# A change to a kernel

A Trainium2 kernel in Tile for eight cores. Each change is traced through the code before it is run; then its result is given, and at the end why.

## The inputs

From the reference program:

~~~python
kernel_name = 'mk_adaln_d1_jaxref_r4_33bfbf'
~~~

The reference program's inputs, by name, type and shape, before any split over the cores:

~~~text
L0_attn_x: bfloat16 [2, 2048, 512]
L0_attn_w_qkv: bfloat16 [1536, 512]
L0_attn_w_swiglu: bfloat16 [4096, 512]
L0_attn_w_out: bfloat16 [512, 2048]
L0_ffn_gate_w: bfloat16 [512, 8]
L0_ffn_w1: bfloat16 [8, 512, 256]
L0_ffn_b1: bfloat16 [8, 256]
L0_ffn_w2: bfloat16 [8, 256, 512]
L0_ffn_b2: bfloat16 [8, 512]
L0_ffn_shared_w1: bfloat16 [512, 512]
L0_ffn_shared_b1: bfloat16 [512]
L0_ffn_shared_w2: bfloat16 [512, 512]
L0_ffn_shared_b2: bfloat16 [512]
L0_c: bfloat16 [2, 512]
L0_wmod: bfloat16 [512, 3072]
~~~

## The kernel

This version passes the check below. Lines that stand in the diff are not repeated here, as marked.

~~~python
import numpy as np
import concourse.bass as bass
import concourse.tile as tile
from concourse import mybir
from concourse.masks import make_identity
from concourse.libnrt import PhysicalAddress, get_dma_mask_from_physical, logical_to_physical_core_id
from contextlib import ExitStack
BF = mybir.dt.bfloat16
F32 = mybir.dt.float32
AF = mybir.ActivationFunctionType
OP = mybir.AluOpType
EPS = 1.1920929e-07
GROUPS = [list(range(8))]
ALL = ("core_a", "core_b", "hbm")
def input_shard_spec():
    return {
        "L0_attn_x": ("core_a", ("core_b", "hbm"), None),
        "L0_attn_w_swiglu": (ALL, None),
        "L0_attn_w_out": (None, ALL),
        "L0_wmod": (None, ALL),
    }
def kernel(tc, ins, outs):
    nc = tc.nc
    out = outs[0]
    x = ins["L0_attn_x"][:]
    c = ins["L0_c"][:]
    w_qkv = ins["L0_attn_w_qkv"][:]
    w_sw = ins["L0_attn_w_swiglu"][:]
    w_out = ins["L0_attn_w_out"][:]
    wmod = ins["L0_wmod"][:]
    gate_w = ins["L0_ffn_gate_w"][:]
    w1 = ins["L0_ffn_w1"][:]
    b1 = ins["L0_ffn_b1"][:]
    w2 = ins["L0_ffn_w2"][:]
    b2 = ins["L0_ffn_b2"][:]
    sw1 = ins["L0_ffn_shared_w1"][:]
# ... lines 37 to 43 stand in the diff
        for r in range(8):
# ... lines 45 to 51 stand in the diff
        cp = st.enter_context(tc.tile_pool(name="const", bufs=1))
# ... lines 53 to 77 stand in the diff
        make_identity(nc, ident[:])
        ones = cp.tile([128, 128], BF, name="ones")
# ... lines 80 to 85 stand in the diff
        nc.gpsimd.affine_select(out=tri[:], in_=ones[:], compare_op=OP.is_ge, fill=0.0,
                                base=0, pattern=[[1, 128]], channel_multiplier=-1)
        identf = cp.tile([128, 128], F32, name="identf")
        warm = mm_tile(name="warm")
        def warm_pe(n):
            for _ in range(n):
                nc.tensor.matmul(warm[:], lhsT=zeros[:, 0:128], rhs=zeros[:], start=True, stop=True)
        def rsqrt(dst, src):
# ... lines 94 to 103 stand in the diff
        wsT = [cp.tile([128, 8, 4, 128], BF, name=f"wsT{i}", tag=f"A{i}") for i in range(4)]
        my_wo = [cp.tile([128, 512], BF, name=f"my_wo{j}") for j in range(2)]
        woT = [cp.tile([128, 8, 512], BF, name=f"woT{j}") for j in range(2)]
        mine = cp.tile([128, 8], F32, name="mine")
        every = cp.tile([128, 8, 8], F32, name="every")
        def ln_stats(mv, src):
            bs = wp.tile([128, 6], F32, name="bs", bufs=4)
            nc.vector.bn_stats(out=bs[:], in_=src)
            nc.vector.bn_aggr(out=mv, in_=bs[:])
        def ln_apply(dst_bf, src, mv, rs):
            nc.vector.tensor_scalar(out=dst_bf, in0=src, scalar1=mv[:, 0:1], scalar2=rs, op0=OP.subtract, op1=OP.mult)
        def layernorm_tile(src, dst_bf):
            mv = wp.tile([128, 2], F32, name="mv", bufs=4)
            ln_stats(mv[:], src)
            rs = wp.tile([128, 1], F32, name="rs", bufs=4)
            nc.vector.tensor_scalar(out=rs[:], in0=mv[:, 1:2], scalar1=1e-5, scalar2=None, op0=OP.add)
            rsqrt(rs[:], rs[:])
# ... lines 121 to 280 stand in the diff
        qps = []
        def q_proj(t):
# ... lines 283 to 289 stand in the diff
            q_norm(t)
        def q_sigmoid(t):
            th = wp.tile([128, 512], F32, name="th", tag="f32t", bufs=3)
            nc.scalar.activation(th[:], qps[t][:], AF.Tanh, scale=qst[:, t:t + 1])
# ... lines 294 to 343 stand in the diff
        brow = cp.tile([20, 128], BF, name="brow")
# ... lines 345 to 353 stand in the diff
        def load_moe():
            for dst in (sws[0:1, 0, 0, 0:1], w1s[0:1, 0, 0, 0:1], w1s[0:1, 4, 0, 0:1], sws[0:1, 1, 0, 0:1], w2s[0:1, 0, 0, 0:1], w2s[0:1, 4, 0, 0:1]):
                nc.gpsimd.memset(dst, 0.0)
            nc.sync.dma_start(sws[:, 0, :, :], sw1.rearrange("(k p) h -> p k h", p=128))
            for e in range(0, 8, 4):
                nc.sync.dma_start(w1s[:, e:e + 4, :, :].rearrange("p e k h -> p (e k) h"), w1[e:e + 4].rearrange("e (k p) h -> p (e k) h", p=128))
            nc.sync.dma_start(sws[:, 1, :, :], sw2.rearrange("(k p) h -> p k h", p=128))
            for e in range(0, 8, 4):
                nc.sync.dma_start(w2s[:, e:e + 4, :, :].rearrange("p e k h -> p (e k) h"), w2[e:e + 4].rearrange("e (k p) h -> p (e k) h", p=128))
        yT = cp.tile([128, 4, 512], BF, name="yT", tag="E")
        crs = cp.tile([128, 8, 8], F32, name="crs")
        crb = cp.tile([128, 8], F32, name="crb")
        car = cp.tile([128, 4, 2, 4], F32, name="car")
        def carries():
            nc.vector.tensor_tensor(out=crs[:], in0=every[:], in1=ctab[:, 0:8].unsqueeze(2).to_broadcast([128, 8, 8]), op=OP.mult)
            nc.vector.tensor_reduce(out=crb[:], in_=crs[:].rearrange("p r f -> p f r"), axis=mybir.AxisListType.X, op=OP.add)
            nc.vector.tensor_tensor(out=car[:].rearrange("p t i b -> p t (i b)"), in0=pre[:].rearrange("p t i b -> p t (i b)"),
                                    in1=crb[:].unsqueeze(1).to_broadcast([128, 4, 8]), op=OP.add)
        def cum(src, t):
            ps = mm_tile((128, 4, 128), name="cum")
# ... lines 374 to 404 stand in the diff
            for i in range(4):
                gps = mm_tile((128, 4, 128), name="gps2")
                ups = mm_tile((128, 4, 128), name="ups")
                for g0, ps in ((4, gps), (0, ups)):
                    for r in range(4):
                        for k in range(4):
                            nc.tensor.matmul(ps[:, r, :], lhsT=wsT[i][:, g0 + r, k, :], rhs=yT[:, k, tok], start=(k == 0), stop=(k == 3))
                sg = wp.tile([128, 4, 128], BF, name="silu", tag="bft", bufs=4)
                nc.scalar.activation(sg[:], gps[:], AF.Silu)
# ... lines 414 to 448 stand in the diff
            nc.vector.tensor_scalar(out=dd[:, 0:1], in0=m8[:, 0:1], scalar1=m8[:, 1:2], scalar2=0.5, op0=OP.subtract, op1=OP.mult)
            nc.scalar.activation(dd[:, 0:1], dd[:, 0:1], AF.Tanh)
            nc.vector.tensor_scalar(out=dd[:, 1:2], in0=dd[:, 0:1], scalar1=-0.5, scalar2=0.5, op0=OP.mult, op1=OP.add)
            nc.vector.tensor_scalar(out=dd[:, 0:1], in0=dd[:, 0:1], scalar1=0.5, scalar2=0.5, op0=OP.mult, op1=OP.add)
            ga = wp.tile([128, 8], F32, name="gaa")
            nc.vector.tensor_scalar(out=ga[:], in0=ls[:], scalar1=m8[:, 0:1], scalar2=dd[:, 0:1], op0=OP.is_equal, op1=OP.mult)
            gb = wp.tile([128, 8], F32, name="gbb")
            nc.vector.tensor_scalar(out=gb[:], in0=ls[:], scalar1=m8[:, 1:2], scalar2=dd[:, 1:2], op0=OP.is_equal, op1=OP.mult)
            nc.vector.tensor_tensor(out=gates[:, t, 0:8], in0=ga[:], in1=gb[:], op=OP.add)
        def gate_transpose(t):
            tp = tp_tile("tpg")
            nc.tensor.transpose(tp[0:9, 0, :], gates[:, t, :], ident[:])
            nc.vector.tensor_copy(gT[0:9, t * 128:(t + 1) * 128], tp[0:9, 0, :])
            if t % 2:
                h = t // 2
                nc.sync.dma_start(gt_d[h], gT[0:8, h * 256:(h + 1) * 256])
                nc.sync.dma_start(gbc[h][:], gt_d[h].unsqueeze(0).to_broadcast([128, 8, 256]))
# ... lines 466 to 497 stand in the diff
        router(1)
        outproj(2)
        hs = cp.tile([128, 20, 512], BF, name="hs", tag="B")
# ... lines 501 to 508 stand in the diff
                        nc.tensor.matmul(ps[:, j, :], lhsT=sws[:, 0, k, (j0 + j) * 128:(j0 + j + 1) * 128], rhs=h2T[:, k, hh], start=(k == 0), stop=(k == 3))
                for j in range(2):
                    nc.scalar.activation(hs[:, 16 + j0 + j, hh], ps[:, j, :], AF.Gelu, bias=bcol[:, 16 + j0 + j:17 + j0 + j])
        def expert1(e, h):
            hh = slice(h * 256, (h + 1) * 256)
            ps = mm_tile((128, 2, 256), name="m1")
            for j in range(2):
                for k in range(4):
                    nc.tensor.matmul(ps[:, j, :], lhsT=w1s[:, e, k, j * 128:(j + 1) * 128], rhs=h2T[:, k, hh], start=(k == 0), stop=(k == 3))
            gl = wp.tile([128, 2, 256], BF, name="gl", bufs=6)
            for j in range(2):
                nc.scalar.activation(gl[:, j, :], ps[:, j, :], AF.Gelu, bias=bcol[:, e * 2 + j:e * 2 + j + 1])
            nc.vector.tensor_tensor(out=hs[:, e * 2:e * 2 + 2, hh], in0=gl[:], in1=gbc[h][:, e:e + 1, :].to_broadcast([128, 2, 256]), op=OP.mult)
        shared1(0)
        outproj(3)
        h2_transpose(2)
        for e in range(8):
            expert1(e, 0)
            if e == 2:
                router(2)
            if e == 3:
# ... lines 530 to 539 stand in the diff
        pieces = [(0, 0, 512), (1, 0, 512), (2, 0, 256), (2, 256, 512), (3, 0, 256), (3, 256, 512)]
        gat = [cp.tile([128, 7, c1 - c0], BF, name=f"gat{i}", tag=f"A{i}" if i < 4 else ("K2", "K1")[i - 4]) for i, (t, c0, c1) in enumerate(pieces)]
        ov = out[:, :, :].rearrange("b (r t p) d -> t p (b r) d", r=4, t=4)
        with tc.collective(replica_groups=GROUPS, shared_outs=[g[:] for g in gat], sems=len(pieces)) as cc:
            for t, c0, c1 in pieces:
                ps = mm_tile((128, c1 - c0), name="m2")
                tok = slice(t * 128, (t + 1) * 128)
                nc.tensor.matmul(ps[:], lhsT=gT[:, tok], rhs=b2s[:, c0:c1], start=True, stop=False)
                for j in range(4):
                    nc.tensor.matmul(ps[:], lhsT=hs[:, 16 + j, tok], rhs=sws[:, 1, j, c0:c1], start=False, stop=False)
                for e in range(8):
# ... lines 551 to 557 stand in the diff
                phys = [logical_to_physical_core_id(base + r, arm.node_id_4) for r in range(8)]
                rank = arm.logical % 8
                me = int(arm) % 128
                if rank == 0:
                    cc.wait_entry_barrier(synchronizes=[g[:] for g in gat])
                    total = sum(bin(get_dma_mask_from_physical(p, me)).count("1") for p in phys[1:])
                    for i, (t, c0, c1) in enumerate(pieces):
                        nc.sync.dma_start(ov[t, :, 0, c0:c1], yo[:, t, c0:c1])
                        cc.wait_inc(cc.sems[i], total, acquire=[gat[i][:]])
                        nc.sync.dma_start(ov[t, :, 1:8, c0:c1], gat[i][:])
                else:
                    root = PhysicalAddress.from_phys(phys[0], node_id=arm.node_id_4)
                    mask = get_dma_mask_from_physical(me, phys[0])
                    for i, (t, c0, c1) in enumerate(pieces):
                        cc.remote_dma(gat[i][:, rank - 1, :], yo[:, t, c0:c1], remote_sem=cc.sems[i],
                                      pid=root.pnc, routing_id=root.rid, dma_engine_mask=mask)
~~~

## The check

Each version is built for the chip and then run in the instruction-level simulator with its race detector on. The run must end, and the outputs must be finite and agree with the reference within bounds. A version can fail by a data race, a semaphore race, a deadlock, NaN or inf, wrong values, a read of memory that it has not written, or a refusal by the build. The simulator fills memory that was never written with NaN and refuses most reads of bytes that still belong to an earlier tile. Tile gives a tile its slot at its first write; tiles of one tag take their slots in the order in which the code first writes them, while other ready work may be reordered; a deadlock over slots is found when the kernel is built.

## Change 1, to the kernel above

~~~diff
--- before.py
+++ after.py
@@ -37,7 +37,6 @@
     sb1 = ins["L0_ffn_shared_b1"][:]
     sw2 = ins["L0_ffn_shared_w2"][:]
     sb2 = ins["L0_ffn_shared_b2"][:]
-    pid = nc.sync.partition_id()
     tab = np.zeros((8, 128, 9), np.float32)
     for p in range(8):
         tab[p, :, 8] = p // 4
@@ -45,7 +44,7 @@
             if r // 4 == p // 4 and r < p:
                 tab[p, :, r] = 1.0
     tab_d = nc.inline_tensor(tab, name="core_tab")
-    gb_d = nc.dram_tensor("gate_rows", [8, 128], F32)
+    gb_d = nc.dram_tensor("gate_rows", [16, 128], F32)
     gt_d = nc.dram_tensor("expert_gates", [2, 8, 256], BF)
     with ExitStack() as st:
         st.enter_context(tc.manual_schedule(engines={mybir.EngineType.PE, mybir.EngineType.Pool, mybir.EngineType.DVE, mybir.EngineType.Activation, mybir.EngineType.SP}))
@@ -53,25 +52,30 @@
         wp = st.enter_context(tc.tile_pool(name="work", bufs=2))
         pp = st.enter_context(tc.tile_pool(name="psum", bufs=2, space=bass.MemoryType.PSUM))
         def mm_tile(shape=(128, 512), name="mm"):
-            return pp.tile(list(shape), F32, name=name, tag="mm", bufs=6)
+            return pp.tile(list(shape), F32, name=name, tag="mm", bufs=5)
         def tp_tile(name="tp"):
-            return pp.tile([128, 8, 128], BF, name=name, tag="tp", bufs=2)
+            return pp.tile([128, 4, 128], BF, name=name, tag="tp", bufs=3)
+        def small_tile(shape, name):
+            full = pp.tile([128, 32], F32, name=name, tag="tp", bufs=3)
+            return full
+        xs = cp.tile([128, 4, 512], BF, name="xs")
+        wk_nat = cp.tile([128, 4, 512], BF, name="wk_nat", tag="G")
         crow = cp.tile([2, 512], BF, name="crow")
         nc.scalar.dma_start(crow[:], c)
-        qn_kv = cp.tile([128, 512], BF, name="qn_kv")
-        qn_q = cp.tile([64, 512], BF, name="qn_q")
-        wq_v = w_qkv.rearrange("(t r c) d -> t r c d", t=3, r=8)
-        wm = cp.tile([128, 4, 384], BF, name="wm")
+        nc.sync.dma_start(xs[:, 0, :], x[0, 0:128, :])
+        wm = cp.tile([128, 4, 384], BF, name="wm", tag="W")
         nc.scalar.dma_start(wm[:], wmod.rearrange("(k p) n -> p k n", p=128))
-        for t in (1, 2):
-            nc.sync.dma_start(qn_kv[(t - 1) * 64:t * 64, :], wq_v[t, bass.ds(pid, 1), :, :].rearrange("o c d -> (o c) d"))
-        xs = cp.tile([128, 4, 512], BF, name="xs")
-        nc.scalar.dma_start(xs[:, 0, :], x[0, 0:128, :])
+        nc.sync.dma_start(xs[:, 1, :], x[0, 128:256, :])
+        nc.sync.dma_start(wk_nat[:], w_qkv[512:1024, :].rearrange("(a p) d -> p a d", p=128))
+        pid = nc.sync.partition_id()
         ctab = cp.tile([128, 9], F32, name="ctab")
         nc.sync.dma_start(ctab[:], tab_d[bass.ds(pid, 1), :, :].rearrange("o a b -> (o a) b"))
-        for t in range(1, 4):
+        qn = cp.tile([128, 512], BF, name="qn")
+        wq_v = w_qkv.rearrange("(t r c) d -> t r c d", t=3, r=8)
+        for i, t in enumerate((2, 0)):
+            nc.sync.dma_start(qn[i * 64:(i + 1) * 64, :], wq_v[t, bass.ds(pid, 1), :, :].rearrange("o c d -> (o c) d"))
+        for t in range(2, 4):
             nc.sync.dma_start(xs[:, t, :], x[0, t * 128:(t + 1) * 128, :])
-        nc.sync.dma_start(qn_q[:], wq_v[0, bass.ds(pid, 1), :, :].rearrange("o c d -> (o c) d"))
         sw_nat = cp.tile([128, 4, 512], BF, name="sw_nat", tag="S")
         wo_nat = cp.tile([128, 4, 256], BF, name="wo_nat")
         ident = cp.tile([128, 128], BF, name="ident")
@@ -80,6 +84,8 @@
         nc.vector.memset(ones[:], 1.0)
         zeros = cp.tile([128, 512], BF, name="zeros")
         nc.vector.memset(zeros[:], 0.0)
+        onef = cp.tile([128, 1], F32, name="onef")
+        nc.vector.memset(onef[:], 1.0)
         mhalf = cp.tile([128, 1], F32, name="mhalf")
         nc.vector.memset(mhalf[:], -0.5)
         tri = cp.tile([128, 128], BF, name="tri")
@@ -94,10 +100,9 @@
             nc.gpsimd.tensor_tensor(out=dst, in0=src, in1=mhalf[:].to_broadcast([128, src.shape[1]]), op=OP.pow)
         mymod = cp.tile([128, 6], F32, name="mymod")
         everym = cp.tile([128, 8, 6], F32, name="everym")
-        my_k = cp.tile([128, 4, 64], BF, name="my_k")
         my_v = cp.tile([128, 4, 64], BF, name="my_v")
         my_q = cp.tile([128, 4, 64], BF, name="my_q")
-        wkT = cp.tile([128, 8, 4, 64], BF, name="wkT", tag="K0")
+        wkT = cp.tile([128, 4, 512], BF, name="wkT", tag="K0")
         wvT = cp.tile([128, 8, 4, 64], BF, name="wvT", tag="K1")
         wqT = cp.tile([128, 8, 4, 64], BF, name="wqT", tag="K2")
         my_ws = [cp.tile([128, 4, 128], BF, name=f"my_ws{i}") for i in range(4)]
@@ -121,160 +126,181 @@
             ln_apply(dst_bf, src, mv, rs[:])
         modc = cp.tile([128, 24], F32, name="modc")
         hT = cp.tile([128, 4, 512], BF, name="hT")
-        def transpose_mod(xn, t, ln, dstT, eng):
+        def x_transpose(xn):
             tp = tp_tile("tpx")
             for d in range(4):
                 nc.tensor.transpose(tp[:, d, :], xn[:, d * 128:(d + 1) * 128], ident[:])
+            return tp
+        def modulate(tp, t, ln, dstT, on_act):
             sh, scl = 12 * ln, 12 * ln + 4
             for d in range(4):
                 dst = dstT[:, d, t * 128:(t + 1) * 128]
-                if eng == 0:
+                if d in on_act:
+                    nc.scalar.activation(dst, tp[:, d, :], AF.Identity,
+                                         scale=modc[:, scl + d:scl + d + 1], bias=modc[:, sh + d:sh + d + 1])
+                else:
                     nc.vector.tensor_scalar(out=dst, in0=tp[:, d, :], scalar1=modc[:, scl + d:scl + d + 1],
                                             scalar2=modc[:, sh + d:sh + d + 1], op0=OP.mult, op1=OP.add)
-                else:
-                    nc.scalar.activation(dst, tp[:, d, :], AF.Identity,
-                                         scale=modc[:, scl + d:scl + d + 1], bias=modc[:, sh + d:sh + d + 1])
         cs = ExitStack()
-        cc = cs.enter_context(tc.collective(replica_groups=GROUPS, shared_outs=[everym[:], wkT[:], wvT[:], wqT[:], *[w[:] for w in wsT], *[w[:] for w in woT], every[:]], sems=11))
+        cc = cs.enter_context(tc.collective(replica_groups=GROUPS, shared_outs=[everym[:], wvT[:], wqT[:], *[w[:] for w in wsT], *[w[:] for w in woT], every[:]], sems=10))
         sems = list(cc.sems)
         def send(dst, src, pat):
             s = sems.pop(0)
             inc = cc.remote_dma_broadcast_einops(dst, src, remote_sem=s, repeat=pat)
             cc.wait_inc(s, inc, acquire=[dst])
-        cps = mm_tile((128, 8), "cps")
+        cps = small_tile((128, 8), "cps")
         warm_pe(2)
         for k in range(4):
             nc.tensor.matmul(cps[:, 2 * k:2 * k + 2], lhsT=crow[:, k * 128:(k + 1) * 128], rhs=ident[0:2, 0:2], start=True, stop=True)
         ce = cp.tile([128, 8], F32, name="ce")
-        nc.scalar.activation(ce[:], cps[:], AF.Exp, scale=-1.0)
+        nc.scalar.activation(ce[:], cps[:, 0:8], AF.Exp, scale=-1.0)
         nc.vector.tensor_scalar(out=ce[:], in0=ce[:], scalar1=1.0, scalar2=None, op0=OP.add)
         nc.vector.reciprocal(ce[:], ce[:])
         sc = cp.tile([128, 4, 2], BF, name="sc")
-        nc.vector.tensor_tensor(out=sc[:].rearrange("p a b -> p (a b)"), in0=cps[:], in1=ce[:], op=OP.mult)
-        mps = mm_tile((128, 3, 2), "mps")
-        warm_pe(3)
+        nc.vector.tensor_tensor(out=sc[:].rearrange("p a b -> p (a b)"), in0=cps[:, 0:8], in1=ce[:], op=OP.mult)
+        mps = small_tile((128, 6), "mps")
+        warm_pe(2)
         for i in range(3):
             for k in range(4):
-                nc.tensor.matmul(mps[:, i, :], lhsT=wm[:, k, i * 128:(i + 1) * 128], rhs=sc[:, k, :], start=(k == 0), stop=(k == 3))
-        nc.scalar.activation(mymod[:].rearrange("p (b i) -> p i b", i=3), mps[:], AF.Copy)
-        send(everym[:], mymod[:], "R p f -> S p R f")
-        warm_pe(1)
+                nc.tensor.matmul(mps[:, 2 * i:2 * i + 2], lhsT=wm[:, k, i * 128:(i + 1) * 128], rhs=sc[:, k, :], start=(k == 0), stop=(k == 3))
         mv1 = cp.tile([128, 4, 2], F32, name="mv1")
         rs1 = cp.tile([128, 4], F32, name="rs1")
+        bs0 = wp.tile([128, 6], F32, name="bs", bufs=4)
+        nc.vector.bn_stats(out=bs0[:], in_=xs[:, 0, :])
+        nc.vector.tensor_copy(mymod[:, 0:3], mps[:, 0:6:2])
+        nc.vector.tensor_tensor(out=mymod[:, 3:6], in0=mps[:, 1:6:2], in1=mymod[:, 0:3], op=OP.subtract)
+        nc.vector.bn_aggr(out=mv1[:, 0, :], in_=bs0[:])
+        nc.vector.tensor_scalar(out=rs1[:, 0:1], in0=mv1[:, 0:1, 1], scalar1=1e-5, scalar2=None, op0=OP.add)
+        send(everym[:], mymod[:], "R p f -> S p R f")
+        rsqrt(rs1[:, 0:1], rs1[:, 0:1])
+        warm_pe(3)
         xns = []
         def ln1_stats(t0, t1):
             for t in range(t0, t1):
                 ln_stats(mv1[:, t, :], xs[:, t, :])
             nc.vector.tensor_scalar(out=rs1[:, t0:t1], in0=mv1[:, t0:t1, 1], scalar1=1e-5, scalar2=None, op0=OP.add)
         def ln1_apply(t):
-            xn = wp.tile([128, 512], BF, name="xn", bufs=4)
+            xn = wp.tile([128, 512], BF, name="xn", bufs=6)
             ln_apply(xn[:], xs[:, t, :], mv1[:, t, :], rs1[:, t:t + 1])
             xns.append(xn)
         def send_w(dst, src):
             send(dst[:].rearrange("p r k c -> p r (k c)"), src[:].rearrange("p k c -> p (k c)"), "R p f -> S p R f")
-        tp = tp_tile("tpk")
-        for d in range(4):
-            nc.tensor.transpose(tp[:, d, :], qn_kv[:, d * 128:(d + 1) * 128], ident[:])
-        ln1_stats(0, 1)
-        nc.vector.tensor_copy(my_k[:], tp[:, 0:4, 0:64])
-        send_w(wkT, my_k)
-        rsqrt(rs1[:, 0:1], rs1[:, 0:1])
-        nc.vector.tensor_copy(my_v[:], tp[:, 0:4, 64:128])
-        send_w(wvT, my_v)
-        warm_pe(3)
+        hsq = cp.tile([128, 4, 512], BF, name="hsq", tag="E")
+        def h_sq(t):
+            tok = slice(t * 128, (t + 1) * 128)
+            nc.gpsimd.tensor_tensor(out=hsq[:, :, tok], in0=hT[:, :, tok], in1=hT[:, :, tok], op=OP.mult)
+        def ws_transpose(i, eng):
+            tp = tp_tile("tps")
+            for d in range(4):
+                nc.tensor.transpose(tp[:, d, :], sw_nat[:, i, d * 128:(d + 1) * 128], ident[:])
+            if eng == 0:
+                nc.vector.tensor_copy(my_ws[i][:], tp[:])
+            else:
+                nc.scalar.activation(my_ws[i][:], tp[:], AF.Copy)
+        ln1_apply(0)
+        ln1_stats(1, 2)
+        rsqrt(rs1[:, 1:2], rs1[:, 1:2])
+        tx0 = x_transpose(xns[0])
+        for a in range(0, 4, 2):
+            kp = pp.tile([128, 2, 4, 128], BF, name="kp", tag="mm", bufs=5)
+            for b in range(2):
+                for d in range(4):
+                    nc.tensor.transpose(kp[:, b, d, :], wk_nat[:, a + b, d * 128:(d + 1) * 128], ident[:])
+            nc.scalar.activation(wkT[:, :, a * 128:(a + 1) * 128], kp[:, 0], AF.Copy)
+            nc.vector.tensor_copy(wkT[:, :, (a + 1) * 128:(a + 2) * 128], kp[:, 1])
+        ln1_apply(1)
+        tx1 = x_transpose(xns[1])
         tp = tp_tile("tpq")
         for d in range(4):
-            nc.tensor.transpose(tp[:, d, 0:64], qn_q[:, d * 128:(d + 1) * 128], ident[0:64, 0:64])
-        nc.scalar.activation(my_q[:], tp[:, 0:4, 0:64], AF.Copy, scale=-1.0)
-        warm_pe(1)
-        ln1_stats(1, 2)
-        ln1_apply(0)
-        rsqrt(rs1[:, 1:2], rs1[:, 1:2])
-        send_w(wqT, my_q)
-        for dst in (sw_nat[0:1, 0, 0:1], wo_nat[0:1, 0, 0:1]):
-            nc.gpsimd.memset(dst, 0.0)
-        nc.sync.dma_start(sw_nat[:], w_sw.rearrange("(a p) d -> p a d", p=128))
-        nc.sync.dma_start(wo_nat[:], w_out.rearrange("(a p) f -> p a f", p=128))
-        mdif = cp.tile([128, 24], F32, name="mdif")
-        mdv = mdif[:].rearrange("p (r i) -> p r i", i=3)
-        nc.vector.tensor_tensor(out=mdv, in0=everym[:, :, 3:6], in1=everym[:, :, 0:3], op=OP.subtract)
-        nc.vector.scalar_tensor_tensor(out=modc[:].rearrange("p (r i) -> p r i", i=3), in0=mdv, scalar=ctab[:, 8:9],
+            nc.tensor.transpose(tp[:, d, :], qn[:, d * 128:(d + 1) * 128], ident[:])
+        nc.vector.scalar_tensor_tensor(out=modc[:].rearrange("p (r i) -> p r i", i=3), in0=everym[:, :, 3:6], scalar=ctab[:, 8:9],
                                        in1=everym[:, :, 0:3], op0=OP.mult, op1=OP.add)
         mod2 = modc[:].rearrange("p (l a) -> p l a", l=2)
         nc.vector.tensor_scalar(out=mod2[:, :, 4:8], in0=mod2[:, :, 4:8], scalar1=1.0, scalar2=None, op0=OP.add)
-        hsq = cp.tile([128, 4, 512], BF, name="hsq", tag="E")
-        def h_sq(t):
-            tok = slice(t * 128, (t + 1) * 128)
-            nc.vector.tensor_tensor(out=hsq[:, :, tok], in0=hT[:, :, tok], in1=hT[:, :, tok], op=OP.mult)
-        def ws_transpose(i):
-            tp = tp_tile("tps")
-            for d in range(4):
-                nc.tensor.transpose(tp[:, d, :], sw_nat[:, i, d * 128:(d + 1) * 128], ident[:])
-            nc.vector.tensor_copy(my_ws[i][:], tp[:, 0:4, :])
-        ln1_apply(1)
-        transpose_mod(xns[0], 0, 0, hT, 0)
-        transpose_mod(xns[1], 1, 0, hT, 1)
-        warm_pe(1)
+        nc.scalar.activation(my_v[:], tp[:, :, 0:64], AF.Copy)
+        send_w(wvT, my_v)
+        modulate(tx0, 0, 0, hT, (2, 3))
         h_sq(0)
-        ln1_stats(2, 3)
-        rsqrt(rs1[:, 2:3], rs1[:, 2:3])
-        ln1_stats(3, 4)
-        rsqrt(rs1[:, 3:4], rs1[:, 3:4])
-        ln1_apply(2)
+        nc.scalar.activation(my_q[:], tp[:, :, 64:128], AF.Copy, scale=-1.0)
+        nc.gpsimd.memset(sw_nat[0:1, 0, 0:1], 0.0)
+        nc.sync.dma_start(sw_nat[:], w_sw.rearrange("(a p) d -> p a d", p=128))
+        send_w(wqT, my_q)
+        modulate(tx1, 1, 0, hT, (2, 3))
+        h_sq(1)
         epsq = cp.tile([128, 4], F32, name="epsq")
         kst = cp.tile([128, 4, 2], F32, name="kst")
         qst = cp.tile([128, 4], F32, name="qst")
         ssqs = cp.tile([128, 8], F32, name="ssqs")
         w_sb = cp.tile([128, 4, 512], BF, name="w_sb", tag="F")
         wv_sb = cp.tile([128, 4, 512], BF, name="wv_sb", tag="G")
-        eq_sb = cp.tile([128, 4, 512], BF, name="eq_sb", tag="S")
+        eq_sb = cp.tile([128, 4, 512], BF, name="eq_sb")
         def proj(part, t):
             ps = mm_tile(name="qkv")
             for d in range(4):
-                rhs = (wqT, wkT, wvT)[part][:, :, d, :]
-                nc.tensor.matmul(ps[:].rearrange("p (a b) -> p a b", a=8), lhsT=hT[:, d, t * 128:(t + 1) * 128], rhs=rhs,
-                                 start=(d == 0), stop=(d == 3))
+                if part == 1:
+                    nc.tensor.matmul(ps[:], lhsT=hT[:, d, t * 128:(t + 1) * 128], rhs=wkT[:, d, :], start=(d == 0), stop=(d == 3))
+                else:
+                    nc.tensor.matmul(ps[:].rearrange("p (a b) -> p a b", a=8), lhsT=hT[:, d, t * 128:(t + 1) * 128],
+                                     rhs=(wqT if part == 0 else wvT)[:, :, d, :], start=(d == 0), stop=(d == 3))
             return ps
         def sum_sq(ps, idx):
             junk = wp.tile([128, 512], BF, name="junk", tag="bft", bufs=4)
             nc.scalar.activation(junk[:], ps[:], AF.Square, scale=512.0 ** -0.5, accum_out=ssqs[:, idx:idx + 1])
         kps = []
-        msp = mm_tile((128, 4), "msp")
         def k_exp(t):
             nc.scalar.activation(w_sb[:, t, :], kps[t][:], AF.Exp, scale=kst[:, t, 1:2])
         def k_mm(t):
             kps.append(proj(1, t))
+        def k_ms(t):
+            msp = small_tile((128, 1), "msp")
+            for d in range(4):
+                nc.tensor.matmul(msp[:, 0:1], lhsT=hsq[:, d, t * 128:(t + 1) * 128], rhs=ones[:, 0:1], start=(d == 0), stop=(d == 3))
+            sum_sq(kps[t], t)
+            nc.vector.tensor_scalar(out=kst[:, t, 0:1], in0=msp[:, 0:1], scalar1=1.0 / 512, scalar2=EPS, op0=OP.mult, op1=OP.add)
+            nc.vector.tensor_scalar(out=epsq[:, t:t + 1], in0=kst[:, t, 0:1], scalar1=EPS, scalar2=None, op0=OP.mult)
         def k_st(t):
-            for d in range(4):
-                nc.tensor.matmul(msp[:, t:t + 1], lhsT=hsq[:, d, t * 128:(t + 1) * 128], rhs=ones[:, 0:1], start=(d == 0), stop=(d == 3))
-            nc.vector.tensor_scalar(out=kst[:, t, 0:1], in0=msp[:, t:t + 1], scalar1=1.0 / 512, scalar2=EPS, op0=OP.mult, op1=OP.add)
-            nc.vector.tensor_scalar(out=epsq[:, t:t + 1], in0=kst[:, t, 0:1], scalar1=EPS, scalar2=None, op0=OP.mult)
-            sum_sq(kps[t], t)
             nc.vector.tensor_tensor(out=kst[:, t, 1:2], in0=ssqs[:, t:t + 1], in1=epsq[:, t:t + 1], op=OP.add)
             rsqrt(kst[:, t, :], kst[:, t, :])
+        def v_proj(t):
+            ps = proj(2, t)
+            nc.vector.scalar_tensor_tensor(out=wv_sb[:, t, :], in0=ps[:], scalar=kst[:, t, 0:1], in1=w_sb[:, t, :], op0=OP.mult, op1=OP.mult)
         k_mm(0)
-        h_sq(1)
-        transpose_mod(xns[2], 2, 0, hT, 0)
+        ln1_stats(2, 3)
+        rsqrt(rs1[:, 2:3], rs1[:, 2:3])
+        k_ms(0)
+        ln1_apply(2)
+        k_st(0)
         k_mm(1)
-        ln1_apply(3)
-        k_st(0)
+        tx2 = x_transpose(xns[2])
+        k_ms(1)
+        modulate(tx2, 2, 0, hT, (2, 3))
         h_sq(2)
-        transpose_mod(xns[3], 3, 0, hT, 0)
-        k_mm(2)
+        ln1_stats(3, 4)
+        rsqrt(rs1[:, 3:4], rs1[:, 3:4])
         k_st(1)
         k_exp(0)
+        k_mm(2)
+        ln1_apply(3)
+        k_ms(2)
+        tx3 = x_transpose(xns[3])
+        modulate(tx3, 3, 0, hT, (2, 3))
         h_sq(3)
-        ws_transpose(0)
-        send_w(wsT[0], my_ws[0])
-        k_mm(3)
         k_st(2)
         k_exp(1)
-        ws_transpose(1)
+        k_mm(3)
+        k_ms(3)
+        ws_transpose(0, 1)
+        send_w(wsT[0], my_ws[0])
+        k_exp(2)
+        k_st(3)
+        v_proj(0)
+        ws_transpose(1, 1)
         send_w(wsT[1], my_ws[1])
-        k_st(3)
-        k_exp(2)
+        v_proj(1)
         k_exp(3)
-        tot = mm_tile((128, 2, 4, 4), "tot")
+        v_proj(2)
+        v_proj(3)
+        tot = small_tile((128, 2, 4, 4), "tot")[:].rearrange("p (i b t) -> p i b t", i=2, b=4)
         def totals(i, src, t):
             for b in range(4):
                 nc.tensor.matmul(tot[:, i, b, t:t + 1], lhsT=src[:, t, b * 128:(b + 1) * 128], rhs=ones[:, 0:1], start=True, stop=True)
@@ -283,7 +309,9 @@
             qps.append(proj(0, t))
         def q_norm(t):
             sum_sq(qps[t], 4 + t)
-            nc.vector.tensor_scalar(out=qst[:, t:t + 1], in0=ssqs[:, 4 + t:5 + t], scalar1=epsq[:, t:t + 1], scalar2=4.0 if t else 1.0, op0=OP.add, op1=OP.mult)
+            q_scale(t)
+        def q_scale(t):
+            nc.vector.tensor_scalar(out=qst[:, t:t + 1], in0=ssqs[:, 4 + t:5 + t], scalar1=epsq[:, t:t + 1], scalar2=1.0 if t < 2 else 4.0, op0=OP.add, op1=OP.mult)
             rsqrt(qst[:, t:t + 1], qst[:, t:t + 1])
         def q_stats(t):
             q_proj(t)
@@ -294,50 +322,35 @@
             nc.gpsimd.tensor_scalar(out=eq_sb[:, t, :], in0=th[:], scalar1=-0.5, scalar2=0.5, op0=OP.mult, op1=OP.add)
         def q_exp(t):
             nc.scalar.activation(eq_sb[:, t, :], qps[t][:], AF.Exp, scale=qst[:, t:t + 1])
-        gB = cp.tile([128, 2, 512], F32, name="gB")
-        gcol = cp.tile([128, 2, 4], F32, name="gcol")
-        gabs = cp.tile([128, 2, 4], F32, name="gabs")
-        grow = cp.tile([8, 128], F32, name="grow")
-        gsrc = mod2[:, :, 8:12]
-        nc.vector.scalar_tensor_tensor(out=gabs[:], in0=gsrc, scalar=-1.0, in1=gsrc, op0=OP.mult, op1=OP.max)
-        nc.vector.tensor_scalar(out=gabs[:], in0=gabs[:], scalar1=0.25, scalar2=2.0, op0=OP.max, op1=OP.mult)
-        nc.vector.tensor_scalar(out=gcol[:], in0=gsrc, scalar1=0.0, scalar2=0.5, op0=OP.is_ge, op1=OP.subtract)
-        nc.vector.tensor_tensor(out=gcol[:], in0=gcol[:], in1=gabs[:], op=OP.mult)
-        nc.vector.tensor_copy(identf[:], ident[:])
         for t in range(4):
-            ps = proj(2, t)
-            nc.vector.scalar_tensor_tensor(out=wv_sb[:, t, :], in0=ps[:], scalar=kst[:, t, 0:1], in1=w_sb[:, t, :], op0=OP.mult, op1=OP.mult)
-            if t < 2:
-                ws_transpose(t + 2)
-                if t == 0:
-                    send_w(wsT[2], my_ws[2])
+            totals(0, w_sb, t)
         q_proj(0)
-        gps = mm_tile((8, 128), "gps")
-        nc.tensor.matmul(gps[:], lhsT=gcol[:].rearrange("p a b -> p (a b)"), rhs=identf[:], start=True, stop=True)
-        nc.vector.tensor_copy(grow[:], gps[:])
-        nc.sync.dma_start(gb_d[:, :], grow[:])
-        nc.sync.dma_start(gB[:].rearrange("p l (a b) -> p (l a) b", a=4), gb_d[:, :].unsqueeze(0).to_broadcast([128, 8, 128]))
-        for i, src in ((0, w_sb), (1, wv_sb)):
-            for t in range(4):
-                totals(i, src, t)
-        nc.vector.tensor_reduce(out=mine[:], in_=tot[:].rearrange("p i b t -> p (i b) t"), axis=mybir.AxisListType.X, op=OP.add)
+        for t in range(4):
+            totals(1, wv_sb, t)
+        mine_in = tot.rearrange("p i b t -> p (i b) t")
+        nc.vector.tensor_reduce(out=mine[:], in_=mine_in, axis=mybir.AxisListType.X, op=OP.add)
         send(every[:], mine[:], "R p f -> S p R f")
         q_norm(0)
-        send_w(wsT[3], my_ws[3])
         q_exp(0)
         q_proj(1)
         tots = cp.tile([128, 2, 4, 4], F32, name="tots")
-        nc.vector.tensor_copy(tots[:], tot[:])
+        nc.vector.tensor_copy(tots[:], tot)
         pre = cp.tile([128, 4, 2, 4], F32, name="pre")
         nc.vector.memset(pre[:, 0], 0.0)
         nc.vector.memset(pre[:, 0, 0], 1e-6)
         for t in range(3):
             nc.vector.tensor_tensor(out=pre[:, t + 1], in0=pre[:, t], in1=tots[:, :, :, t], op=OP.add)
+        ws_transpose(2, 0)
+        send_w(wsT[2], my_ws[2])
+        q_norm(1)
+        q_exp(1)
+        nc.gpsimd.memset(wo_nat[0:1, 0, 0:1], 0.0)
+        nc.sync.dma_start(wo_nat[:], w_out.rearrange("(a p) f -> p a f", p=128))
         def wo_transpose(j):
             tp = tp_tile("tpo")
             for d in range(4):
                 nc.tensor.transpose(tp[:, d, :], wo_nat[:, d, j * 128:(j + 1) * 128], ident[:])
-            nc.scalar.activation(my_wo[j][:].rearrange("p (a b) -> p a b", a=4), tp[:, 0:4, :], AF.Copy)
+            nc.scalar.activation(my_wo[j][:].rearrange("p (a b) -> p a b", a=4), tp[:], AF.Copy)
             send(woT[j][:], my_wo[j][:], "R p f -> S p R f")
         gw = cp.tile([128, 4, 8], BF, name="gw")
         nc.sync.dma_start(gw[:], gate_w.rearrange("(k p) e -> p k e", p=128))
@@ -345,9 +358,6 @@
         nc.sync.dma_start(brow[0:16, :], b1.rearrange("e (a b) -> (e a) b", a=2))
         nc.sync.dma_start(brow[16:20, :], sb1.rearrange("(a b) -> a b", a=4))
         b2s = cp.tile([128, 512], BF, name="b2s")
-        nc.gpsimd.memset(b2s[:], 0.0)
-        nc.sync.dma_start(b2s[0:8, :], b2)
-        nc.sync.dma_start(b2s[8:9, :], sb2.rearrange("(o d) -> o d", o=1))
         sws = cp.tile([128, 2, 4, 512], BF, name="sws")
         w1s = cp.tile([128, 8, 4, 256], BF, name="w1s")
         w2s = cp.tile([128, 8, 2, 512], BF, name="w2s")
@@ -374,31 +384,36 @@
             for b in range(4):
                 nc.tensor.matmul(ps[:, b, :], lhsT=src[:, t, b * 128:(b + 1) * 128], rhs=tri[:], start=True, stop=True)
             return ps
-        dens = [None] * 4
+        dens = {}
         def new_den(t):
-            dens[t] = wp.tile([128, 4, 128], F32, name="dens", bufs=2)
+            dens[t] = [wp.tile([128, 2, 128], F32, name="dens", bufs=4) for _ in range(2)]
+        def den(t, b):
+            return dens[t][b // 2][:, b % 2, :]
         def eq_transpose(t):
             tp = tp_tile("tpe")
             for b in range(4):
                 nc.tensor.transpose(tp[:, b, :], eq_sb[:, t, b * 128:(b + 1) * 128], ident[:])
             return tp
         def y_den(ps, t, b):
-            nc.vector.scalar_tensor_tensor(out=dens[t][:, b, :], in0=ps[:, b, :], scalar=car[:, t, 0, b:b + 1], in1=dens[t][:, b, :], op0=OP.add, op1=OP.mult)
+            nc.vector.scalar_tensor_tensor(out=den(t, b), in0=ps[:, b, :], scalar=car[:, t, 0, b:b + 1], in1=den(t, b), op0=OP.add, op1=OP.mult)
+        def y_inv(t, h):
+            nc.scalar.activation(dens[t][h][:], dens[t][h][:], AF.Abs_reciprocal_sqrt)
+            nc.scalar.activation(dens[t][h][:], dens[t][h][:], AF.Square)
         def y_num(ps, t, b, out):
-            nc.vector.scalar_tensor_tensor(out=out, in0=ps[:, b, :], scalar=car[:, t, 1, b:b + 1], in1=dens[t][:, b, :], op0=OP.add, op1=OP.mult)
+            nc.vector.scalar_tensor_tensor(out=out, in0=ps[:, b, :], scalar=car[:, t, 1, b:b + 1], in1=den(t, b), op0=OP.add, op1=OP.mult)
         late = {}
         def y_piece(tb):
             t, b = tb
             if b == 0:
                 cw, cv = cum(w_sb, t), cum(wv_sb, t)
                 new_den(t)
+                for bb in range(4):
+                    nc.scalar.activation(den(t, bb), cw[:, bb, :], AF.Identity, bias=car[:, t, 0, bb:bb + 1])
                 late[t] = cv, eq_transpose(t)
-                for bb in range(4):
-                    nc.scalar.activation(dens[t][:, bb, :], cw[:, bb, :], AF.Identity, bias=car[:, t, 0, bb:bb + 1])
-            nc.vector.reciprocal(dens[t][:, b, :], dens[t][:, b, :])
-            y_num(late[t][0], t, b, dens[t][:, b, :])
-            if b == 3:
-                nc.vector.tensor_tensor(out=yT[:, :, t * 128:(t + 1) * 128], in0=dens[t][:], in1=late[t][1][:, 0:4, :], op=OP.mult)
+            nc.vector.reciprocal(den(t, b), den(t, b))
+            y_num(late[t][0], t, b, den(t, b))
+            if b % 2:
+                nc.vector.tensor_tensor(out=yT[:, b - 1:b + 1, t * 128:(t + 1) * 128], in0=dens[t][b // 2][:], in1=late[t][1][:, b - 1:b + 1, :], op=OP.mult)
         act = cp.tile([128, 16, 512], BF, name="act", tag="B")
         def swiglu(t, hooks={}):
             tok = slice(t * 128, (t + 1) * 128)
@@ -414,35 +429,66 @@
                 nc.vector.tensor_tensor(out=act[:, i:16:4, tok], in0=ups[:], in1=sg[:], op=OP.mult)
                 for fn, a in hooks.get(i, ()):
                     fn(a)
-        x2 = cp.tile([128, 4, 512], F32, name="x2", tag="H")
+        x2 = cp.tile([128, 4, 512], F32, name="x2", tag="S")
         h2T = cp.tile([128, 4, 512], BF, name="h2T", tag="F")
         gates = cp.tile([128, 4, 9], BF, name="gates")
         gT = cp.tile([128, 512], BF, name="gT")
-        nc.gpsimd.memset(gT[:], 0.0)
         gbc = [cp.tile([128, 8, 256], BF, name=f"gbc{h}", tag=f"K{h}") for h in range(2)]
         nc.vector.memset(gates[:], 1.0)
         xn2 = [None] * 4
         def outproj(t):
             ps = mm_tile(name="ops")
             tok = slice(t * 128, (t + 1) * 128)
-            for d in range(4):
-                nc.tensor.matmul(ps[:, d * 128:(d + 1) * 128], lhsT=hT[:, d, tok], rhs=ident[:], start=(d == 0), stop=False)
             for f in range(16):
-                nc.tensor.matmul(ps[:], lhsT=act[:, f, tok], rhs=woT[f % 2][:, f // 2, :], start=False, stop=(f == 15))
-            nc.vector.tensor_tensor(out=x2[:, t, :], in0=ps[:], in1=gB[:, 0, :], op=OP.mult)
-            nc.vector.tensor_tensor(out=x2[:, t, :], in0=x2[:, t, :], in1=xs[:, t, :], op=OP.add)
-            xn = wp.tile([128, 512], BF, name="xn", bufs=4)
+                nc.tensor.matmul(ps[:], lhsT=act[:, f, tok], rhs=woT[f % 2][:, f // 2, :], start=(f == 0), stop=(f == 15))
+            tm = wp.tile([128, 512], F32, name="tm", tag="f32t", bufs=3)
+            nc.vector.tensor_tensor(out=tm[:], in0=ps[:], in1=gB[:, 0:4, :].rearrange("p a b -> p (a b)"), op=OP.mult)
+            nc.vector.tensor_tensor(out=x2[:, t, :], in0=tm[:], in1=x2[:, t, :], op=OP.add)
+            xn = wp.tile([128, 512], BF, name="xn", bufs=6)
             layernorm_tile(x2[:, t, :], xn[:])
             xn2[t] = xn
+        gB = cp.tile([128, 16, 128], F32, name="gB", tag="W")
+        gcol = cp.tile([128, 4, 4], F32, name="gcol")
+        gabs = cp.tile([128, 2, 4], F32, name="gabs")
+        grow = cp.tile([16, 128], F32, name="grow")
+        def gate_rows(_):
+            nc.vector.tensor_copy(identf[:], ident[:])
+            gsrc = mod2[:, :, 8:12]
+            nc.vector.scalar_tensor_tensor(out=gabs[:], in0=gsrc, scalar=-1.0, in1=gsrc, op0=OP.mult, op1=OP.max)
+            nc.vector.tensor_scalar(out=gabs[:], in0=gabs[:], scalar1=0.25, scalar2=2.0, op0=OP.max, op1=OP.mult)
+            nc.vector.tensor_scalar(out=gcol[:, 0:2, :], in0=gsrc, scalar1=0.0, scalar2=0.5, op0=OP.is_ge, op1=OP.subtract)
+            nc.vector.tensor_tensor(out=gcol[:, 0:2, :], in0=gcol[:, 0:2, :], in1=gabs[:], op=OP.mult)
+            nc.vector.tensor_tensor(out=gcol[:, 2, :], in0=gcol[:, 0, :], in1=modc[:, 4:8], op=OP.mult)
+            nc.vector.tensor_tensor(out=gcol[:, 3, :], in0=gcol[:, 0, :], in1=modc[:, 0:4], op=OP.mult)
+        def gate_spread(_):
+            gps = mm_tile((16, 128), "gps")
+            nc.tensor.matmul(gps[:], lhsT=gcol[:].rearrange("p a b -> p (a b)"), rhs=identf[:], start=True, stop=True)
+            nc.vector.tensor_copy(grow[:], gps[:])
+            nc.sync.dma_start(gb_d[:, :], grow[:])
+            nc.sync.dma_start(gB[:], gb_d[:, :].unsqueeze(0).to_broadcast([128, 16, 128]))
+        def residual(t):
+            g = gB[:].rearrange("p (l a) b -> p l (a b)", l=4)
+            nc.gpsimd.tensor_tensor(out=x2[:, t, :], in0=xns[t][:], in1=g[:, 2, :], op=OP.mult)
+            nc.gpsimd.tensor_tensor(out=x2[:, t, :], in0=x2[:, t, :], in1=g[:, 3, :], op=OP.add)
+            nc.gpsimd.tensor_tensor(out=x2[:, t, :], in0=x2[:, t, :], in1=xs[:, t, :], op=OP.add)
+        bcol = cp.tile([128, 20], F32, name="bcol")
+        def bias_cols(_):
+            bps = tp_tile("bps")
+            nc.tensor.transpose(bps[:, 0, 0:20], brow[:], ident[0:20, 0:20])
+            nc.vector.tensor_copy(bcol[:], bps[:, 0, 0:20])
+            for dst in (b2s, gT):
+                nc.gpsimd.memset(dst[:], 0.0)
+            nc.sync.dma_start(b2s[0:8, :], b2)
+            nc.sync.dma_start(b2s[8:9, :], sb2.rearrange("(o d) -> o d", o=1))
         def h2_transpose(t):
-            transpose_mod(xn2[t], t, 1, h2T, 1)
+            modulate(x_transpose(xn2[t]), t, 1, h2T, range(4) if t < 3 else ())
         def router(t):
             tok = slice(t * 128, (t + 1) * 128)
-            lg = mm_tile((128, 8), "lg")
+            lg = small_tile((128, 8), "lg")
             for d in range(4):
-                nc.tensor.matmul(lg[:], lhsT=h2T[:, d, tok], rhs=gw[:, d, :], start=(d == 0), stop=(d == 3))
+                nc.tensor.matmul(lg[:, 0:8], lhsT=h2T[:, d, tok], rhs=gw[:, d, :], start=(d == 0), stop=(d == 3))
             ls = wp.tile([128, 8], F32, name="ls")
-            nc.vector.tensor_copy(ls[:], lg[:])
+            nc.vector.tensor_copy(ls[:], lg[:, 0:8])
             m8 = wp.tile([128, 8], F32, name="m8")
             nc.vector.max(out=m8[:], in_=ls[:])
             dd = wp.tile([128, 2], F32, name="dd")
@@ -466,32 +512,47 @@
         cw, cv = cum(w_sb, 0), cum(wv_sb, 0)
         new_den(0)
         tp = eq_transpose(0)
-        nc.vector.tensor_scalar(out=dens[0][:], in0=tp[:, 0:4, :], scalar1=1.0, scalar2=None, op0=OP.add)
-        q_norm(1)
+        for h in range(2):
+            nc.vector.tensor_scalar(out=dens[0][h][:], in0=tp[:, 2 * h:2 * h + 2, :], scalar1=1.0, scalar2=None, op0=OP.add)
+        cw1, cv1 = cum(w_sb, 1), cum(wv_sb, 1)
         q_proj(2)
+        tp = eq_transpose(1)
+        new_den(1)
+        for h in range(2):
+            nc.scalar.activation(dens[1][h][:], tp[:, 2 * h:2 * h + 2, :], AF.Identity, bias=onef[:])
+        ajunk = cp.tile([128, 1], F32, name="ajunk")
+        nc.scalar.activation(ajunk[:], onef[:], AF.Abs_reciprocal_sqrt)
+        sum_sq(qps[2], 6)
         q_proj(3)
+        ws_transpose(3, 1)
+        send_w(wsT[3], my_ws[3])
         carries()
+        for h in range(2):
+            for b in (2 * h, 2 * h + 1):
+                y_den(cw, 0, b)
+            y_inv(0, h)
+        for h in range(2):
+            for b in (2 * h, 2 * h + 1):
+                y_den(cw1, 1, b)
+            y_inv(1, h)
+            for b in (2 * h, 2 * h + 1):
+                y_num(cv, 0, b, yT[:, b, 0:128])
         for b in range(4):
-            y_den(cw, 0, b)
-        nc.scalar.activation(dens[0][:], dens[0][:], AF.Abs_reciprocal_sqrt)
-        nc.scalar.activation(dens[0][:], dens[0][:], AF.Square)
-        for b in range(4):
-            y_num(cv, 0, b, yT[:, b, 0:128])
-        def q_late(t):
-            if t > 1:
-                q_norm(t)
-            q_sigmoid(t)
-        bps = tp_tile("bps")
-        nc.tensor.transpose(bps[:, 0, 0:20], brow[:], ident[0:20, 0:20])
-        bcol = cp.tile([128, 20], F32, name="bcol")
-        nc.vector.tensor_copy(bcol[:], bps[:, 0, 0:20])
+            y_num(cv1, 1, b, yT[:, b, 128:256])
+        q_scale(2)
+        q_norm(3)
+        nc.scalar.activation(ajunk[:], onef[:], AF.Silu)
+        q_sigmoid(2)
+        q_sigmoid(3)
         yp = lambda t, *bs: [(y_piece, (t, b)) for b in bs]
-        swiglu(0, {0: [(q_late, 1), (q_late, 2)], 1: [*yp(1, 0, 1), (wo_transpose, 0)], 2: [*yp(1, 2, 3), (wo_transpose, 1)], 3: [(q_late, 3)]})
+        swiglu(0, {0: [(gate_rows, 0), (gate_spread, 0)], 1: [*yp(2, 0, 1), (wo_transpose, 0)], 2: [*yp(2, 2, 3), (wo_transpose, 1)], 3: [(bias_cols, 0)]})
         cs.close()
         load_moe()
-        swiglu(1, {i: yp(2, i) for i in range(4)})
+        for t in range(4):
+            residual(t)
+        swiglu(1, {i: yp(3, i) for i in range(4)})
         outproj(0)
-        swiglu(2, {0: yp(3, 0), 1: yp(3, 1), 2: [(h2_transpose, 0), *yp(3, 2)], 3: yp(3, 3)})
+        swiglu(2, {2: [(h2_transpose, 0)]})
         router(0)
         outproj(1)
         swiglu(3, {0: [(gate_transpose, 0)], 2: [(h2_transpose, 1)]})
@@ -501,8 +562,9 @@
         def shared1(h):
             hh = slice(h * 256, (h + 1) * 256)
             for j0 in range(0, 4, 2):
-                if h == 0 and j0 == 2:
-                    gate_transpose(1)
+                if j0 == 2:
+                    for t in ((1,), (2, 3))[h]:
+                        gate_transpose(t)
                 ps = mm_tile((128, 2, 256), name="m1")
                 for j in range(2):
                     for k in range(4):
@@ -530,10 +592,7 @@
                 h2_transpose(3)
             if e == 6:
                 router(3)
-            if e == 7:
-                gate_transpose(2)
         shared1(1)
-        gate_transpose(3)
         for e in range(8):
             expert1(e, 1)
         yo = cp.tile([128, 4, 512], BF, name="yo", tag="G")
@@ -551,7 +610,7 @@
                     for j in range(2):
                         nc.tensor.matmul(ps[:], lhsT=hs[:, e * 2 + j, tok], rhs=w2s[:, e, j, c0:c1], start=False, stop=(e == 7 and j == 1))
                 tm = wp.tile([128, c1 - c0], F32, name="tm", tag="f32t", bufs=3)
-                nc.vector.tensor_tensor(out=tm[:], in0=ps[:], in1=gB[:, 1, c0:c1], op=OP.mult)
+                nc.vector.tensor_tensor(out=tm[:], in0=ps[:], in1=gB[:, 4:8, :].rearrange("p a b -> p (a b)")[:, c0:c1], op=OP.mult)
                 nc.vector.tensor_tensor(out=yo[:, t, c0:c1], in0=tm[:], in1=x2[:, t, c0:c1], op=OP.add)
             for arm in tc.SwitchCoreId([mybir.EngineType.Pool, mybir.EngineType.SP]):
                 base = arm.logical - arm.logical % 8
~~~

### Trace

1. Diff in order.
 - `pid` moves below three SP DMAs; `gb_d` becomes [16,128].
 - Tag mm 6→5 slots, tp 2→3 at [128,4,128]; `small_tile` joins tp.
 - `wk_nat` (tag G) loads all K weights; `wm` takes tag W; `qn` replaces `qn_kv`/`qn_q`; `onef` is new.
 - `wkT` becomes local [128,4,512]; shared_outs and sems go 11→10.
 - `mymod` carries a difference; LN, K, V and Q phases are reordered; `h_sq` moves to Pool.
 - `tot`, `msp`, `lg`, `cps`, `mps` become small tiles; `eq_sb` loses tag S; `x2` takes S.
 - `dens` splits in halves; token tile 1 joins the early path.
 - `gB` grows to 16 rows (tag W); `residual`, `gate_rows`, `gate_spread`, `bias_cols` are new; `outproj` drops the identity matmuls.
 - `gate_transpose(2)` and `(3)` move into `shared1(1)`.

2. PSUM banks: mm 5 plus tp 3 is 8, exactly the eight banks the Trainium skill's PSUM page gives. `kp` is 2·4·128·2 = 2048 bytes, one bank; `tot` is 32 fp32, 128 bytes. Fits.

3. SBUF, bytes per partition.
 - Const pool: xs 4096, G 4096, crow 1024, W 8192, qn 1024, S 8192, wo_nat 2048, ident/ones/tri 768, zeros 1024, identf 512, my_v/my_q 1024, K0–K2 12288, my_ws 4096, A0–A3 32768, my_wo 2048, woT 16384, hT 4096, E 4096, F 4096, eq_sb 4096, b2s 1024, sws 8192, w1s and w2s 32768, B 20480, gT 1024, grow 512. The 32-byte-padded small tiles bring it to about 182272.
 - Work pool: xn 6144, bft 4096, f32t 6144, dens 4096, gl 6144, small ones 704: 27328.
 - Total about 209600 against about 212,800. It fits by about 3 KiB.

4. K weights. Row 512 + r·64 + c of `w_qkv` lands at `wkT` column r·64+c through `a*128`, a = 0..3, the column order of the `a=8` view used for q and v. `qn` rows 0–63 hold t=2 (v) and 64–127 hold t=0 (q); the copies take 0:64 for `my_v` and 64:128 for `my_q` with -1. Consistent.

5. Modulation. `mps[:, 0:6:2]` is columns 0,2,4 (batch 0); `mps[:, 1:6:2]` minus that is the difference. `modc` = difference·flag + batch 0, as before. Only one operand is in PSUM. The three k-groups in `mps` close one after another, so a later `start` clears no open sum.

6. Semaphores. Sends: everym, wvT, wqT, wsT0, wsT1, every, wsT2, wsT3, woT0, woT1: ten, against `sems=10`, popped in the same order on each core. Both woT sends sit in hooks of `swiglu(0)`, before `cs.close()`. Counts match.

7. Tag tp. `tx0`, `tx1`, `tpq` are live together: three. `cps` and `mps` have been read by then; `mymod` is computed without them. `msp` for t=0 follows the `my_q` copy and `modulate(tx0)`. `tx2` and `msp` coexist as two. `tot` stays from `totals(0,...)` to `tots`, with no other tp tile between. Later `late[2][1]`, `tpo` and the next transpose are at most three. Closed.

8. Tag mm, five slots: does `q_proj(3)` starve? Before it, q0 and q1 are finished by `q_exp(0)` and `q_exp(1)`, and v0–v3 by their own DVE reads. Live then: cw, cv, cw1, cv1 and q2, exactly five. q3 needs a sixth, so PE holds at `q_proj(3)` until a tile whose last reader is later in the code is freed.
 The nearest is cw, last read by `y_den(cw, 0, b)`, b = 0..3, on DVE. These need `car` from `carries()`, hence `every`, sent earlier; `dens[0]`, written by DVE from `eq_transpose(0)`, ahead of q3 on PE; and cw. Does DVE reach b = 2,3 through ACT? `y_inv(0, 0)` sits between in the code, but on ACT, and touches only `dens[0][0]`; b = 2,3 write `dens[0][1]`, a separate tile.

9. ACT itself: the copy in `ws_transpose(3, 1)` waits on PE behind q3, and `y_inv` follows that copy. DVE first needs ACT at `y_num(cv, 0, b)`, after all four `y_den(cw...)`. `y_den(cw1, ...)` needs `dens[1]`, written on ACT before that copy. So DVE frees cw, PE runs q3, then the transposes, ACT and the rest. `send_w(wsT[3], ...)` comes after the `every` send. No cycle.

10. Remaining mm traffic. q2 and q3 end at `q_sigmoid`. In `swiglu`, gps2 and ups plus one held `cv`, or `cw`/`cv` beside them, stay within five. Earlier, at k3 only k2 and k3 are unread: `k_exp(1)` precedes `k_mm(3)`.

11. Reused tags. `x2` (S) is first written in `residual`, after the last `sw_nat` transpose. `gB` (W) follows the `wm` matmuls. `wv_sb` (G) follows the `wk_nat` transposes. `yT` (E) follows the `hsq` reads in `k_ms(3)`. `h2T` (F) follows `cum(w_sb, 3)`, which moved into `swiglu(1)`. xn with six buffers: xns hold four, `outproj(0)` and `(1)` take two, `outproj(2)` needs xns[0], freed by `residual(0)` on Pool. All ordered.

12. y values. t=0 and t=1: dens = 1+exp(-q), times (cw+carry), then Abs_reciprocal_sqrt and Square give 1/|x|, then times (cv+carry). `q_scale` has 1.0 for t<2 and 4.0 for tanh(x/2), matching exp on 0,1 and `q_sigmoid` on 2,3. `sum_sq(qps[2], 6)` fills the column `q_scale(2)` reads. `yT` columns: 0 and 1 early, 2 in `swiglu(0)`, 3 in `swiglu(1)`, each before its `swiglu(t)`.

13. Residual. Before: (proj + h)·g + xs. Now h·g splits as xn·(g·scale) + g·shift. `gcol` row 2 uses `modc[:, 4:8]`, already plus one; row 3 uses `modc[:, 0:4]`. `l=4` views select rows 2 and 3; the tail uses `gB[:, 4:8, :]`, layer 1. `gate_spread` writes gB before `residual` reads it.

14. Operand rules. Pool work (`h_sq`, `residual`, memsets) touches only SBUF. DVE and ACT both read one bank in `kp` and `modulate`; the Trainium skill's PSUM page calls simultaneous access a collision, but these are accesses of one tile, which the scheduler serialises per bank. `b2s` and `gT` are zeroed in `bias_cols` before `gate_transpose(0)` and the b2 matmul. `gate_transpose(2)` and `(3)` follow `router(3)` at e == 6 and precede `expert1(e, 1)`.

15. Weighing. No fault survived. The riskiest new access is the first write of `q_proj(3)` into a full mm tag; `y_den(cw, 0, b)` on separate half tiles closes it without ACT. SBUF is tight but fits. The forecast is that the version passes, with residual doubt over slots.

Verdict before the run: it passes the check (chance of passing: 79 in 100).

### Result

The version passed the check.

## Why change 1 passed

A near version deadlocked:

~~~text
concourse.bass_interp.DeadlockException: Deadlock detected!
Tile eq_sb_283 (needed by I-471, InstActivation from kernel.py::324) is waiting for a slot of tag 'S' of pool 'const' (bufs=1); all of that tag's slots are held by sw_nat_123.
If the tiles on a line above must be live at the same time, raise bufs= for their tag or give some of them another tag.
Core 0, ins I-494, InstActivation from kernel.py::248 deadlocked waiting for instruction I-471, InstActivation from kernel.py::324 to start in instruction I-494
Core 0, ins I-495, InstTensorScalarPtr from kernel.py::314 deadlocked waiting for instruction I-494, InstActivation from kernel.py::248 to complete in instruction I-495
[cut]
~~~

From that version to this one:

~~~diff
--- before.py
+++ after.py
@@ -64,5 +64,5 @@
         nc.scalar.dma_start(crow[:], c)
         nc.sync.dma_start(xs[:, 0, :], x[0, 0:128, :])
-        wm = cp.tile([128, 4, 384], BF, name="wm")
+        wm = cp.tile([128, 4, 384], BF, name="wm", tag="W")
         nc.scalar.dma_start(wm[:], wmod.rearrange("(k p) n -> p k n", p=128))
         nc.sync.dma_start(xs[:, 1, :], x[0, 128:256, :])
@@ -234,5 +234,5 @@
         w_sb = cp.tile([128, 4, 512], BF, name="w_sb", tag="F")
         wv_sb = cp.tile([128, 4, 512], BF, name="wv_sb", tag="G")
-        eq_sb = cp.tile([128, 4, 512], BF, name="eq_sb", tag="S")
+        eq_sb = cp.tile([128, 4, 512], BF, name="eq_sb")
         def proj(part, t):
             ps = mm_tile(name="qkv")
@@ -430,5 +430,5 @@
                 for fn, a in hooks.get(i, ()):
                     fn(a)
-        x2 = cp.tile([128, 4, 512], F32, name="x2")
+        x2 = cp.tile([128, 4, 512], F32, name="x2", tag="S")
         h2T = cp.tile([128, 4, 512], BF, name="h2T", tag="F")
         gates = cp.tile([128, 4, 9], BF, name="gates")
@@ -448,5 +448,5 @@
             layernorm_tile(x2[:, t, :], xn[:])
             xn2[t] = xn
-        gB = cp.tile([128, 16, 128], F32, name="gB")
+        gB = cp.tile([128, 16, 128], F32, name="gB", tag="W")
         gcol = cp.tile([128, 4, 4], F32, name="gcol")
         gabs = cp.tile([128, 2, 4], F32, name="gabs")
~~~

The weakest place is tag `S`. `sw_nat` fills it, and this change moves `ws_transpose(2, 0)` and `ws_transpose(3, 1)`, its last readers, behind `q_exp(0)`, the first writer of `eq_sb`. The line that keeps it right is `eq_sb = cp.tile([128, 4, 512], BF, name="eq_sb")`, a tag of its own.

The near version gave `eq_sb` tag `S`, and its message says so: `eq_sb_283` (I-471, the `q_exp` activation) waits for a slot held by `sw_nat_123`. That slot frees only after `ws_transpose(3, 1)`, which PE issues after `eq_transpose(0)`; that reads the `eq_sb` which `q_exp(0)` has not written. I-494, by its line the Square in `sum_sq`, waits behind I-471 on ACT, and I-495, the `q_scale` operation, waits for I-494. These are followers of the cycle.

The rule comes from the message and the check's text: a slot passes on only when the earlier tile's readers are done, and is claimed at first write. `S` now goes to `x2`, first written by `residual`, after the last `sw_nat` transpose. Before the change `eq_sb` could share `S`, because `ws_transpose(t + 2)` ran before the first `q_exp`. The near version yields no program, so no chip is involved.

The trace in hindsight. The forecast was right, but the near version's fault was only half tested: step 11 clears `x2` on `S`, and only step 1 notes "`eq_sb` loses tag S", without asking whether sharing could still work. Step 8 decided the mm slots: five live tiles, and `y_den(cw, 0, b)` frees one.

Step 9 is false in "DVE first needs ACT at `y_num(cv, 0, b)`": `y_den(cw1, 1, b)` comes earlier and reads `dens[1]`, which ACT writes. The step's next sentence shows that dependency, and the conclusion holds, since those ACT writes precede the `ws_transpose(3, 1)` copy.

Step 7 is false in "`mymod` is computed without them" if "them" means `cps` and `mps`: both writes of `mymod` read `mps`, as step 5 says. Its slot count stands, since those reads come before `tx0` in the code.

Step 3 recounts to 182272 + 27328 = 209600 of about 212,800. The pass settles the remaining doubt over slots and space.

To carry over. When a change moves the last reader of a tile past the first write of another tile of the same one-slot tag, check whether an engine's order puts that reader behind a read of the new tile.
